# A change to a kernel

A Trainium2 kernel in raw Bass. Each change is traced through the code before it is run; then its result is given, and at the end why.

## The inputs

The reference program's inputs, by name, type and shape:

~~~text
L0_attn_a_x: float32 [32, 256, 128]
L0_attn_a_Wq: float32 [128, 128]
L0_attn_a_Wk: float32 [128, 128]
L0_attn_a_Wq2: float32 [128, 128]
L0_attn_a_Wk2: float32 [128, 128]
L0_attn_a_Wv: float32 [128, 128]
L0_attn_a_Wproj: float32 [128, 128]
L0_attn_b_W_charge: float32 [1, 128]
L0_attn_b_b_charge: float32 [1]
L0_attn_b_W_shell: float32 [64, 128]
L0_attn_b_b_shell: float32 [64]
L0_attn_b_omega: float32 [32, 64]
L0_attn_b_rff_bias: float32 [32]
L0_attn_b_W_combine: float32 [64, 320]
L0_attn_b_W_v: float32 [128, 128]
L0_attn_b_b_v: float32 [128]
L0_attn_b_W_out: float32 [128, 128]
L0_attn_b_b_out: float32 [128]
L0_attn_b_log_temp: float32 []
L0_ffn_centroids: float32 [8, 128]
L0_ffn_ln_g: float32 [128]
L0_ffn_ln_b: float32 [128]
L0_ffn_w1: float32 [8, 128, 512]
L0_ffn_b1: float32 [8, 512]
L0_ffn_w2: float32 [8, 512, 128]
L0_ffn_b2: float32 [8, 128]
~~~

## The kernel

This version passes the check below. Parts that the changes do not touch are left out, as marked.

~~~python
import math
from contextlib import ExitStack
import concourse.bass as bass
from concourse import mybir
F32 = mybir.dt.float32
BF16 = mybir.dt.bfloat16
I32 = mybir.dt.int32
U32 = mybir.dt.uint32
U16 = mybir.dt.uint16
ALU = mybir.AluOpType
ACT = mybir.ActivationFunctionType
AX = mybir.AxisListType
P = 128
D = 128
B, T = 32, 256
TOKENS = B * T
TILES = TOKENS // P
PER = T // P
# ... lines 19 to 24 left out
SLOTS = CAP // P
# ... lines 26 to 29 left out
GROUP = 4
PASSES = 8
CHUNKS = 8
CANDS = 15
# ... lines 34 to 38 left out
def wait_apart(eng, semaphore, value, passed):
    eng.wait_ge(semaphore, value)
    eng.sem_inc(passed, 1)
class Chain:
    def __init__(self, eng, sem):
        self.eng, self.sem, self.n = eng, sem, 0
    def __call__(self, ins):
        self.n += 1
        ins.then_inc(self.sem, 1)
        self.eng.wait_ge(self.sem, self.n)
# ... lines 49 to 56 left out
def build(nc, d):
    with ExitStack() as whole:
        def keep(name, shape, dt=F32):
            return whole.enter_context(nc.sbuf_tensor(name, shape, dt))
        k = {
# ... lines 62 to 65 left out
            "halves": keep("halves", [P, TILES, 6]),
# ... lines 67 to 109 left out
def load_constants(sp, d, k, cent_cleared):
    sp.dma_start(k["gain"][:], d["L0_ffn_ln_g"].rearrange("(d a) -> d a", a=1)).then_inc(k["norm_consts"], 16)
    sp.dma_start(k["bias"][:], d["L0_ffn_ln_b"].rearrange("(d a) -> d a", a=1)).then_inc(k["norm_consts"], 16)
    sp.wait_ge(cent_cleared, 1)
    sp.dma_start(k["cent"][:, 0:E], d["centroids_t"]).then_inc(k["norm_consts"], 16)
    for name in ("digits", "weight", "before", "lanes", "place", "eighth"):
        sp.dma_start(k[name][:], d["c_" + name]).then_inc(k["consts"], 16)
# ... lines 117 to 119 left out
    for dst, src in ((w_all[:, 0:SHELL], d["w_shell_t"]), (w_all[:, SHELL:SHELL + 1], d["w_charge_t"]),
# ... lines 121 to 128 left out
        sp.dma_start(dst, src).then_inc(k["b_consts"], 16)
def statistics(nc, sem, k, tag, twice=False):
    with ExitStack() as ctx:
        def sb(name, shape, dt=F32):
            return ctx.enter_context(nc.sbuf_tensor(f"{name}_{tag}", shape, dt))
        halves = k["halves"]
# ... lines 135 to 144 left out
        with nc.Block() as block:
            @block.vector
            def _(dve):
                link = Chain(dve, step)
                link(dve.memset(eps[:], EPS))
                link(dve.tensor_tensor(moment[:], halves[:, :, 2], halves[:, :, 5], ALU.add))
                link(dve.tensor_tensor(gap[:], halves[:, :, 1], halves[:, :, 4], ALU.subtract))
                link(dve.tensor_tensor(msum[:], halves[:, :, 1], halves[:, :, 4], ALU.add))
                link(dve.tensor_tensor(gap2[:], gap[:], gap[:], ALU.mult))
                dve.scalar_tensor_tensor(var[:], gap2[:], D / 4.0, moment[:], ALU.mult, ALU.add).then_inc(var_done, 1)
                dve.wait_ge(std_done, 1)
                link(dve.reciprocal(k["rstd"][:], std[:]))
                link(dve.scalar_tensor_tensor(k["shift"][:], msum[:], -0.5, k["rstd"][:], ALU.mult, ALU.mult))
                if twice:
                    link(dve.tensor_tensor(gap[:], var[:], k["rstd"][:], ALU.mult))
                    link(dve.tensor_tensor(var[:], gap[:], k["rstd"][:], ALU.mult))
                    dve.tensor_scalar(k["rstd_1"][:], k["rstd"][:], 1.0, None, ALU.add).then_inc(var_done, 1)
                    dve.wait_ge(std_done, 2)
                    link(dve.reciprocal(gap2[:], std[:]))
                    link(dve.tensor_tensor(k["rstd_2"][:], k["rstd"][:], gap2[:], ALU.mult))
                    link(dve.tensor_tensor(k["shift_2"][:], k["shift"][:], gap2[:], ALU.mult))
            @block.scalar
            def _(act):
                act.wait_ge(step, 1)
                for n in range(2 if twice else 1):
                    act.wait_ge(var_done, n + 1)
                    if n:
                        act.wait_ge(step, 9)
                    act.activation(std[:], var[:], ACT.Sqrt, bias=eps[:], scale=1.0 / D).then_inc(std_done, 1)
def attention_a(nc, sem, d, k):
    QUADS = H // 4
    HALVES = QUADS // 2
    KINDS = 2
    STEPS = 3 * HALVES
    GROUPS = [(0, 1, 0), (1, 1, 0), (0, 1, 1), (1, 1, 1), (0, 0, 0), (0, 0, 1)]
    LAG = 3
# ... lines 181 to 188 stand in the diff
            return ctx.enter_context(nc.sbuf_tensor(f"{name}_aa", shape, dt))
        def ps(name, shape):
            return ctx.enter_context(nc.psum_tensor(f"{name}_aa", shape, F32))
        w_qk = sb("w_qk", [P, 2, QUADS, KINDS, 32])
        w_v = sb("w_v", [P, D])
        w_proj = sb("w_proj", [P, D])
        rope = sb("rope", [P, PER, 2, DH])
        causal = sb("causal", [P, P])
        own = sb("own", [P, 4])
        xn = sb("xn", [P, PER, D])
        xn_t = sb("xn_t", [P, T])
        straight = sb("straight", [P, PER, 4 * H, DH])
        crossed = sb("crossed", [P, PER, 4 * H, DH])
        roped = sb("roped", [P, PER, 2, HALVES, P])
        q_t = [sb(f"q_t{i}", [P, HALVES, 4, T]) for i in range(2)]
        k_t = [sb(f"k_t{i}", [P, HALVES, T]) for i in range(2)]
        v = [sb(f"v{i}", [P, PER, QUADS * (4 * 32 + DH)]) for i in range(2)]
        first = [sb(f"first{i}", [P, 2, 4 * P]) for i in range(2)]
        patt = [sb(f"patt{i}", [P, 2, 4, P]) for i in range(LAG)]
        z_t = sb("z_t", [P, T])
        eps = sb("eps", [P, 1])
        warm = sb("warm", [P, 1])
        moment = sb("moment", [P, TILES])
        gap = sb("gap", [P, TILES])
        gap2 = sb("gap2", [P, TILES])
        msum = sb("msum", [P, TILES])
        var = sb("var", [P, TILES])
        std = sb("std", [P, TILES])
        p_first = [ps(f"p_first{i}", [P, 512]) for i in range(2)]
        p_second = [ps(f"p_second{i}", [P, 512]) for i in range(ROOMS)]
        p_turn = ps("p_turn", [P, 512])
        p_misc = ps("p_misc", [P, 512])
        p_z = ps("p_z", [P, 512])
        x_loaded = [sem(f"aa_x_loaded{q}") for q in range(SHARES)]
        ident_loaded = sem("aa_ident_loaded")
        cent_cleared = sem("aa_cent_cleared")
        eps_set = sem("aa_eps_set")
        halves_done = sem("aa_halves_done")
        moments_done = sem("aa_moments_done")
        gap2_done = sem("aa_gap2_done")
        var_done = sem("aa_var_done")
        std_done = sem("aa_std_done")
        rstd_done = sem("aa_rstd_done")
        shift_done = sem("aa_shift_done")
        weights = sem("aa_weights_loaded")
        cleared = sem("aa_values_cleared")
        own_done = sem("aa_own_rows_done")
        xn_done = sem("aa_xn_done")
        xt_done = sem("aa_xt_done")
        xt_copied = sem("aa_xt_copied")
        v_done = sem("aa_v_done")
        v_copied = sem("aa_v_copied")
        proj_done = sem("aa_projections_done")
        terms_done = sem("aa_rotation_terms_done")
        roped_done = sem("aa_roped_done")
        turned = sem("aa_turned")
        q_spread = sem("aa_queries_spread")
        k_copied = sem("aa_keys_copied")
        first_done = sem("aa_first_scores_done")
        second_done = sem("aa_second_scores_done")
        first_copied = sem("aa_first_scores_copied")
        patt_done = sem("aa_pattern_done")
        masked = sem("aa_masked")
        z_done = sem("aa_z_done")
        z_copied = sem("aa_z_copied")
        y_done = sem("aa_y_done")
        x_added = sem("aa_x_added")
        measured = sem("aa_x_measured")
        def plan(eng, turn):
            for g in range(SHARES):
                turn(g, g % 2, 3)
            with eng.Fori(0, (B - 3 - SHARES) // 2) as i:
                for par in range(2):
                    turn(2 * i + SHARES + par, (SHARES + par) % 2, 3)
            turn(B - 3, 1, 2)
            turn(B - 2, 0, 1)
            turn(B - 1, 1, 0)
        def at(n, count=1):
            return slice(n, n + count) if isinstance(n, int) else bass.ds(n, count)
        def later(g):
            return not isinstance(g, int) or g > 0
        with nc.Block() as block:
# ... lines 271 to 277 stand in the diff
            def _(pool):
                for t in v:
                    pool.memset(t[:], 0.0).then_inc(cleared, 1)
                pool.wait_ge(weights, 128)
                def add(g, t):
                    pool.wait_ge(terms_done, 3 * (PER * g + t + 1))
                    if later(g):
                        pool.wait_ge(turned, 2 * g)
                    pool.tensor_tensor(roped[:, t, :, :, :].rearrange("p s h e -> p (s h e)"), straight[:, t, :, :].rearrange("p s e -> p (s e)"),
                                       crossed[:, t, :, :].rearrange("p s e -> p (s e)"), ALU.add).then_inc(roped_done, 1)
                def mask(g, n):
                    for b in range(2):
                        pool.wait_ge(patt_done, 2 * (STEPS * g + n) + b + 1)
                        pool.tensor_tensor(patt[n % LAG][:, b, :, :], patt[n % LAG][:, b, :, :], causal[:, None, :].broadcast_to([P, 4, P]),
                                           ALU.mult).then_inc(masked, 1)
                add(0, 0)
                add(0, 1)
                add(1, 0)
                def turn(g, par, more):
                    if more:
                        add(g + 1, 1)
                    for n in DIAGONAL:
                        mask(g, n)
                    if more >= 2:
                        add(g + 2, 0)
                plan(pool, turn)
            @block.scalar
            def _(act):
                act.dma_start(k["ident"][:], d["c_ident"]).then_inc(ident_loaded, 16)
                for s in range(4):
                    side, kind = s // 2, s % 2
                    act.dma_start(w_qk[:, side, :, kind, :], d["w_qk"][:, s, :].rearrange("p (q e) -> p q e", q=QUADS)).then_inc(weights, 16)
                act.dma_start(rope[:], d["c_rope"]).then_inc(weights, 16)
                act.dma_start(w_v[:], d["w_v_t"]).then_inc(weights, 16)
                act.dma_start(causal[:], d["c_causal"]).then_inc(weights, 16)
                act.dma_start(w_proj[:], d["w_proj_t"]).then_inc(weights, 16)
# ... lines 314 to 325 stand in the diff
                        n = PER * g + t
                        act.activation(xn[:, t, :], k["x"][:, at(n), :].rearrange("p a e -> p (a e)"), ACT.Identity,
                                       bias=k["shift"][:, at(n)], scale=k["rstd"][:, at(n)]).then_inc(xn_done, 1)
                def copy_xt(g):
                    act.wait_ge(xt_done, g + 1)
                    if later(g):
                        act.wait_ge(v_done, g)
                    act.activation(xn_t[:], p_misc[:, 0:T], ACT.Identity).then_inc(xt_copied, 1)
                def copy_v(g, par):
                    act.wait_ge(v_done, g + 1)
                    for t in range(PER):
                        spread = v[par][:, t, :].rearrange("p (q r) -> p q r", q=QUADS)[:, :, 0:4 * 32]
                        act.activation(spread.rearrange("p q (c w) -> p q c w", c=4)[:, :, :, 0:DH],
                                       p_misc[:, T + t * P:T + (t + 1) * P].rearrange("p (q c e) -> p q c e", q=QUADS, e=DH),
                                       ACT.Identity).then_inc(v_copied, 1)
                def spread_queries(g, par, pads):
                    act.wait_ge(turned, 2 * g + 1)
                    for j in pads:
                        act.activation(q_t[par][:, :, j, :], p_turn[:, :].rearrange("p (h q) -> p h q", h=HALVES), ACT.Identity,
                                       scale=own[:, j:j + 1]).then_inc(q_spread, 1)
                def copy_keys(g, par):
                    act.wait_ge(turned, 2 * g + 2)
                    act.activation(k_t[par][:], p_turn[:, :].rearrange("p (h q) -> p h q", h=HALVES), ACT.Identity).then_inc(k_copied, 1)
                def copy_first(g, n):
                    for b in range(2):
                        unit = 2 * (STEPS * g + n) + b
                        act.wait_ge(first_done, unit + 1)
                        if later(g) or n >= 2:
                            act.wait_ge(patt_done, unit - 3)
                        act.activation(first[n % 2][:, b, :], p_first[b][:], ACT.Identity).then_inc(first_copied, 1)
                def copy_z(g):
# ... lines 357 to 365 left out
                act.wait_ge(own_done, 1)
                copy_v(0, 0)
                spread_queries(0, 0, range(4))
                copy_xt(1)
                copy_keys(0, 0)
                normalise(2)
                def turn(g, par, more):
                    copy_first(g, 0)
                    copy_first(g, 1)
                    if later(g):
                        copy_z(g - 1)
                    copy_first(g, 2)
                    if more:
                        copy_v(g + 1, 1 - par)
                        spread_queries(g + 1, 1 - par, (0, 1))
                    copy_first(g, 3)
                    if more:
                        spread_queries(g + 1, 1 - par, (2, 3))
                    copy_first(g, 4)
                    if more:
                        copy_keys(g + 1, 1 - par)
                    if more >= 2:
                        copy_xt(g + 2)
                    copy_first(g, 5)
                    if more >= 3:
                        normalise(g + 3)
                    if isinstance(g, int) and g + 1 < SHARES:
                        deviations(g + 1)
                plan(act, turn)
                copy_z(B - 1)
            @block.vector
# ... lines 397 to 408 stand in the diff
                    dve.tensor_tensor(msum[:, part], means[:, :, 0], means[:, :, 1], ALU.add).then_inc(moments_done, 1)
                    dve.wait_ge(moments_done, 3 * q + 3)
                    dve.tensor_tensor(gap2[:, part], gap[:, part], gap[:, part], ALU.mult).then_inc(gap2_done, 1)
# ... lines 412 to 422 stand in the diff
                dve.tensor_reduce(own[:], k["ident"][:].rearrange("p (r j e) -> p j r e", r=4, j=4), AX.XY, ALU.add).then_inc(own_done, 1)
                dve.wait_ge(weights, 128)
                def rotate(g, t):
                    dve.wait_ge(proj_done, PER * g + t + 1)
                    if later(g):
                        dve.wait_ge(roped_done, PER * (g - 1) + t + 1)
                    src = p_turn[:, :].rearrange("p (s e) -> p s e", e=DH)
                    dve.tensor_tensor(straight[:, t, :, :], src, rope[:, t, 0, None, :].broadcast_to([P, 4 * H, DH]),
                                      ALU.mult).then_inc(terms_done, 1)
                    for a in range(2):
                        here, there = slice(a * DH // 2, (a + 1) * DH // 2), slice((1 - a) * DH // 2, (2 - a) * DH // 2)
                        dve.tensor_tensor(crossed[:, t, :, there], src[:, :, here], rope[:, t, 1, None, here].broadcast_to([P, 4 * H, DH // 2]),
                                          ALU.mult).then_inc(terms_done, 1)
                def product(g, n):
                    for b in range(2):
                        unit = 2 * (STEPS * g + n) + b
                        dve.wait_ge(first_copied, unit + 1)
                        dve.wait_ge(second_done, unit + 1)
                        if b == 0 and (later(g) or n >= LAG):
                            dve.wait_ge(z_done, STEPS * g + n - LAG + 1)
                        dve.tensor_tensor(patt[n % LAG][:, b, :, :].rearrange("p h q -> p (h q)"), p_second[(2 * n + b) % ROOMS][:],
                                          first[n % 2][:, b, :], ALU.mult).then_inc(patt_done, 1)
                def add_x(g):
                    dve.wait_ge(y_done, g + 1)
                    xs = k["x"][:, at(PER * g, PER), :]
                    dve.scalar_tensor_tensor(xs, p_misc[:, 0:T].rearrange("p (t e) -> p t e", t=PER), 1.0 / (DH * DH),
                                             xs, ALU.mult, ALU.add).then_inc(x_added, 1)
                    dve.wait_ge(x_added, g + 1)
                    for t in range(PER):
                        dve.bn_stats(k["halves"][:, at(PER * g + t), :].rearrange("p a s -> p (a s)"),
                                     k["x"][:, at(PER * g + t), :].rearrange("p a e -> p (a e)")).then_inc(measured, 1)
                rotate(0, 0)
# ... lines 455 to 473 stand in the diff
                plan(dve, turn)
                add_x(B - 1)
            @block.tensor
            def _(pe):
                pe.wait_ge(ident_loaded, 16)
                pe.wait_ge(weights, 128)
                def turn_xn(g):
                    pe.wait_ge(xn_done, PER * g + PER)
                    if later(g):
                        pe.wait_ge(v_copied, PER * g)
                    if not isinstance(g, int) or g > 2:
                        pe.wait_ge(x_added, g - 2)
                    for t in range(PER):
                        mm = pe.transpose(p_misc[:, t * P:(t + 1) * P], xn[:, t, :], k["ident"][:])
                    mm.then_inc(xt_done, 1)
                def projection(g, t):
                    pe.wait_ge(xt_copied, g + 1)
                    if t:
                        pe.wait_ge(terms_done, 3 * (PER * g + 1))
                    elif later(g):
                        pe.wait_ge(k_copied, g)
                    for c in range(4):
                        mm = pe.matmul(p_turn[32 * c:32 * c + 32, :], xn_t[:, t * P + 32 * c:t * P + 32 * c + 32],
                                       w_qk[:].rearrange("p s q n e -> p (s q n e)"), start=True, stop=True)
                    mm.then_inc(proj_done, 1)
                def values(g):
                    pe.wait_ge(xt_copied, g + 1)
                    for t in range(PER):
                        for c in range(4):
                            mm = pe.matmul(p_misc[32 * c:32 * c + 32, T + t * P:T + (t + 1) * P],
                                           xn_t[:, t * P + 32 * c:t * P + 32 * c + 32], w_v[:], start=True, stop=True)
# ... lines 505 to 514 left out
                def scores(g, par, n):
# ... lines 516 to 522 left out
                    for kind in range(KINDS):
                        for b in range(2):
                            rows = slice(32 * (2 * b + kind), 32 * (2 * b + kind) + 32)
# ... lines 526 to 549 left out
                def output(g):
                    pe.wait_ge(z_copied, g + 1)
                    pe.wait_ge(v_copied, PER * min(g + 3, B) if isinstance(g, int) else PER * g + 3 * PER)
# ... lines 553 to 565 left out
                def turn(g, par, more):
                    scores(g, par, 0)
                    if later(g):
                        z(g - 1, 1 - par, 4)
                    if more:
                        projection(g + 1, 1)
                    scores(g, par, 1)
                    if later(g):
                        z(g - 1, 1 - par, 5)
                    if more:
                        values(g + 1)
                    scores(g, par, 2)
                    z(g, par, 0)
                    if more:
                        turn_side(g + 1, 0)
                    scores(g, par, 3)
                    z(g, par, 1)
                    if later(g):
                        output(g - 1)
                    scores(g, par, 4)
                    z(g, par, 2)
                    if more:
                        turn_side(g + 1, 1)
                    if more >= 2:
                        turn_xn(g + 2)
                    scores(g, par, 5)
                    z(g, par, 3)
                    if more >= 2:
                        projection(g + 2, 0)
                plan(pe, turn)
                z(B - 1, 1, 4)
                z(B - 1, 1, 5)
                output(B - 1)
def normalise_for_experts(nc, sem, d, k, norm_rows, layer):
# ... lines 600 to 602 left out
    with ExitStack() as ctx:
# ... lines 604 to 628 left out
        def plan(eng, turn):
            for g in range(steps):
                turn(g, g % NB, g // NB)
        def at(n, count=1):
            return slice(n, n + count) if isinstance(n, int) else bass.ds(n, count)
        with nc.Block() as block:
            @block.sync
            def _(sp):
                for counter in (copied, scored, scores_copied, scores_turned, placed):
                    sp.sem_inc(counter, 2)
                for counter in stored:
                    sp.sem_inc(counter, ROOM)
                sp.sem_inc(turned, NB)
                def turn(g, b, i):
                    sp.wait_ge(norm_done, GROUP * g + GROUP)
                    sp.dma_start(rows[:, at(GROUP * g, GROUP), :], norm[b][:]).then_inc(stored[b], 16)
                plan(sp, turn)
                for counter in stored:
                    sp.wait_ge(counter, ROOM + 16 * (steps // NB))
            @block.vector
            def _(dve):
                def turn(g, b, i):
                    dve.wait_ge(stored[b], ROOM + 16 * i)
                    dve.wait_ge(turned, g + 1)
                    for j in range(GROUP):
                        n = GROUP * g + j
                        dve.tensor_scalar(norm[b][:, j, :], k["x"][:, at(n), :].rearrange("p a e -> p (a e)"), k["rstd_2"][:, at(n)],
                                          k["shift_2"][:, at(n)], ALU.mult, ALU.add).then_inc(norm_done, 1)
                    if g >= NB:
                        place(g - NB, b)
# ... lines 659 to 676 left out
            def _(pe):
# ... lines 678 to 690 left out
                def turn(g, b, i):
                    if not isinstance(g, int) or g < steps - 1:
                        turn_rows(g + 1, b + 1)
                    pe.wait_ge(copied, g + 3)
                    pe.wait_ge(scores_copied, g + 1)
                    for j in range(GROUP):
                        mm = pe.matmul(p_sc[b % 2][32 * j:32 * j + 32, 0:P], k["cent"][:], norm_t[b % 2][:, j, :], start=True, stop=True)
                    mm.then_inc(scored, 1)
                    if g >= 2:
                        turn_scores(g - 2, b % 2)
# ... lines 701 to 708 left out
                def turn(g, b, i):
                    act.wait_ge(turned, g + NB + 1)
                    act.wait_ge(scored, g + 1)
                    act.activation(norm_t[b % 2][:], p_t[b % 2][:, :].rearrange("p (j q) -> p j q", j=GROUP),
                                   ACT.Identity, bias=k["bias"][:, 0:1], scale=k["gain"][:, 0:1]).then_inc(copied, 1)
                    if g:
                        copy_scores(g - 1)
# ... lines 716 to 721 left out
def experts(nc, sem, d, k, norm_rows, ffn_rows, layer):
# ... lines 723 to 728 left out
    with ExitStack() as ctx:
# ... lines 730 to 733 left out
        digits, weight, before = k["digits"], k["weight"], k["before"]
# ... lines 735 to 744 left out
        count = sb("count", [P, CANDS])
# ... lines 746 to 752 left out
        ahead = sb("ahead", [P, 1])
# ... lines 754 to 825 left out
        def plan(eng, turn):
            for e in range(E + 2):
                turn(e, e % 2, e // 2)
        def does(e):
            if not isinstance(e, int):
# ... lines 831 to 840 left out
        with nc.Block() as block:
            @block.sync
            def _(sp):
                def store_x():
                    for q in range(parts):
                        tiles = slice(q * TILES // parts, (q + 1) * TILES // parts)
                        sp.wait_ge(x_done, (q + 1) * TILES // parts)
                        sp.dma_start(ffn_rows.rearrange("(n p) d -> p n d", p=P)[:, tiles, :], k["x"][:, tiles, :]).then_inc(x_stored, 16)
                def turn(e, par, half):
                    if isinstance(e, int) and e >= E:
                        return
                    at = bass.ds(e, 1) if not isinstance(e, int) else slice(e, e + 1)
                    w1_src = d["L0_ffn_w1"][at, :, :].rearrange("a p f -> (a p) f")
                    w2_src = d["L0_ffn_w2"][at, :, :].rearrange("a (p c) n -> (a p) c n", c=FC)
                    b1_src = d["L0_ffn_b1"][at, :].rearrange("a (p c) -> (a p) c", c=FC)
                    b2_src = d["L0_ffn_b2"][at, :].broadcast_to([P, D])
                    if not isinstance(e, int) or e > 1:
                        sp.wait_ge(y_copied, 2 * e - 2)
                    sp.dma_start(w1[par][:], w1_src).then_inc(wl[par], 16)
                    sp.dma_start(w2[par][:], w2_src).then_inc(wl[par], 16)
                    sp.dma_start(b1[par][:], b1_src).then_inc(wl[par], 16)
                    sp.dma_start(b2[par][:], b2_src).then_inc(wl[par], 16)
                    if e == 1:
                        store_x()
                plan(sp, turn)
            @block.vector
            def _(dve):
# ... lines 868 to 882 left out
                def listing(l, par):
# ... lines 884 to 905 left out
                    def tiles():
                        if not isinstance(l, int) or l > 0:
# ... lines 908 to 911 left out
                    def lane_chunk(c):
                        if c == 0 and (not isinstance(l, int) or l > 0):
# ... lines 914 to 929 left out
                def turn(e, par, half):
# ... lines 931 to 939 left out
                    if isinstance(e, int) and e >= E:
                        return
                    at = bass.ds(e, 1) if not isinstance(e, int) else slice(e, e + 1)
# ... lines 943 to 958 left out
                    for n in range(PASSES):
# ... lines 960 to 962 left out
                        for part in range(2):
                            mine = keys[:, part * TILES // 2:(part + 1) * TILES // 2].rearrange("p (a n w) -> p a n w", a=1, w=WIDE)
                            dve.tensor_tensor(reach[:, part, :, :].rearrange("p c (n w) -> p c n w", w=WIDE),
# ... lines 966 to 968 left out
                        if n == HALF:
                            note(dve.tensor_scalar(level[:], high_of[:], high_limit[:, 0:1], None, ALU.is_equal))
                            dve.wait_ge(tops_counted, e + 1)
                            link(dve.tensor_reduce(ahead[:], p_rank[:, 3 * TILES:4 * TILES], AX.X, ALU.add))
                            link(dve.tensor_scalar(wanted[:], ahead[:], -1.0, float(CAP), ALU.mult, ALU.add))
# ... lines 974 to 976 left out
                        link(dve.tensor_reduce(count[:], p_cnt[:, 0:SPAN * CANDS].rearrange("p (c n) -> p c n", c=CANDS), AX.X, ALU.add))
                        if j > 1:
                            dve.wait_ge(prefixed, PREFIXES * e + (HALF - 2) * (n // HALF) + j - 1)
                        link(dve.scalar_tensor_tensor(passed[:], count[:], wanted[:, 0:1] if low else float(CAP),
# ... lines 981 to 1006 left out
            def _(pe):
                pe.wait_ge(consts, 16 * 6)
                pe.wait_ge(sv, SETUP)
                def turn(e, par, half):
                    seek, lists, compute = does(e)
                    c = e - 2
                    rest = compute and (not isinstance(e, int) or c > 0)
                    def turn_rows(h):
# ... lines 1015 to 1017 left out
                        if not isinstance(e, int) or c > 0 or h > 0:
# ... lines 1019 to 1029 left out
                    def down(t, c=c, par=par):
                        pe.wait_ge(gelu_done, 8 * c + (4 if t < 4 else 8))
                        if t % 4 == 0 and (not isinstance(c, int) or c > 0):
# ... lines 1033 to 1056 left out
                    def rank_chosen(l, lpar):
                        pe.wait_ge(chosen_done, l + 1)
                        if not isinstance(l, int) or l > 0:
# ... lines 1060 to 1070 left out
                    if isinstance(e, int) and e == E + 1:
# ... lines 1072 to 1116 left out
            def _(act):
# ... lines 1118 to 1121 left out
                def turn(e, par, half):
                    _, _, compute = does(e)
                    if not compute:
                        return
                    c = e - 2
                    later = not isinstance(e, int) or c > 0
                    def copy_rows(h):
                        act.wait_ge(rt_done, 2 * c + h + 1)
                        if later:
                            act.wait_ge(up_done, 8 * c)
                        act.activation(rows_t[:, h * 512:(h + 1) * 512], p_t[:], ACT.Identity, bias=k["bias"][:, 0:1],
                                       scale=k["gain"][:, 0:1]).then_inc(rt_copied, 1)
                    def gelu(m):
                        f, h = m % FC, m // FC
                        act.wait_ge(up_done, 8 * c + m + 1)
                        if later:
                            act.wait_ge(down_done, 2 * c)
                        act.wait_ge(wl[par], 64 * half)
                        act.activation(hid[:, f, h * 512:(h + 1) * 512], p_h[m % 2][:], ACT.Gelu_apprx_tanh,
                                       bias=b1[par][:, f:f + 1]).then_inc(gelu_done, 1)
                    def copy_y(h, c, par):
                        act.wait_ge(down_done, 2 * c + h + 1)
                        if c >= 2:
                            act.wait_ge(scattered[par], 16 * SLOTS * (c // 2))
                        act.activation(yb[par][:, 4 * h:4 * h + 4, :], p_y[h][:, :].rearrange("p (t n) -> p t n", n=D),
                                       ACT.Identity).then_inc(y_copied, 1)
                    for h in range(2):
                        if later:
                            copy_y(h, c - 1, 1 - par)
                        copy_rows(h)
                    for m in range(8):
                        gelu(m)
                    if isinstance(e, int) and e == E + 1:
                        copy_y(0, c, par)
                        copy_y(1, c, par)
                plan(act, turn)
            @block.gpsimd
            def _(pool):
                pool.wait_ge(consts, 16 * 6)
                def gather(l, lpar):
                    if not isinstance(l, int) or l > 1:
# ... lines 1163 to 1167 left out
                def scatter(c, par, half, h):
                    part = slice(h * SLOTS // 2, (h + 1) * SLOTS // 2)
# ... lines 1170 to 1172 left out
                    for j in range(part.start, part.stop):
# ... lines 1174 to 1176 left out
                def turn(e, par, half):
                    _, lists, compute = does(e)
                    if compute and (not isinstance(e, int) or e > 2):
                        for h in range(2):
                            scatter(e - 3, 1 - par, half, h)
                    if lists:
                        gather(lists[0], 1 - par)
                    for l in lists[1:]:
                        gather(l, par)
                    if isinstance(e, int) and e == E + 1:
                        for h in range(2):
                            scatter(e - 2, par, half, h)
# ... lines 1189 to 1191 left out
def load_rows(nc, sem, k, rows_dram):
# ... lines 1193 to 1197 left out
    with nc.Block() as block:
        @block.sync
        def _(sp):
            for g in range(steps):
                sp.dma_start(k["x"][:, g * per:(g + 1) * per, :], rows[:, g * per:(g + 1) * per, :]).then_inc(loaded[g], 16)
        @block.vector
        def _(dve):
            for g in range(steps):
                dve.wait_ge(loaded[g], 16)
                for n in range(g * per, (g + 1) * per):
                    dve.bn_stats(k["halves"][:, n, :], k["x"][:, n, :]).then_inc(measured, 1)
# ... lines 1209 to 1218 left out
def features(nc, d, k, sem, values, phases, powers, decay):
# ... lines 1220 to 1222 left out
    with ExitStack() as ctx:
# ... lines 1224 to 1252 left out
        product = sem("fe_weight_product")
# ... lines 1254 to 1263 left out
        def plan(eng, turn):
            with eng.Fori(0, steps // 2 - 1) as i:
# ... lines 1266 to 1269 left out
        def at(n, count=1):
            return slice(n, n + count) if isinstance(n, int) else bass.ds(n, count)
        with nc.Block() as block:
            @block.sync
            def _(sp):
                for counter in (*copied, *turned, *made, ss_done):
                    sp.sem_inc(counter, ROOM)
                sp.sem_inc(kept, ROOM + 4)
            @block.tensor
            def _(pe):
                pe.wait_ge(loaded, 16 * 18)
                pe.matmul(p_w[:, 0:RFF], w_shell[:], omega_t[:], start=True, stop=True).then_inc(product, 1)
                pe.matmul(p_w[:, RFF:2 * RFF], b_shell[:], omega_t[:], start=True, stop=True).then_inc(product, 1)
# ... lines 1283 to 1290 left out
                def turn(g, par, i, more):
                    if more:
                        turn_rows(g + 1, 1 - par, i + par)
                    pe.wait_ge(copied[par], ROOM + i + 1)
                    pe.wait_ge(kept, ROOM + 4 * g)
                    for j in range(GROUP):
                        mm = pe.matmul(p_f[par][j // 2][:, (j % 2) * 256:(j % 2) * 256 + W], a_t[par][:, j, :], w_all[:],
                                       start=True, stop=True)
                    mm.then_inc(made[par], 1)
                plan(pe, turn)
            @block.scalar
            def _(act):
# ... lines 1303 to 1315 left out
                def turn(g, par, i, more):
                    if more:
                        normalise(g + 1, 1 - par, i + par)
                    act.wait_ge(turned[par], ROOM + i + 1)
                    act.wait_ge(made[par], ROOM + i)
                    act.activation(a_t[par][:], p_t[par][:, :].rearrange("p (j q) -> p j q", j=GROUP),
                                   ACT.Identity).then_inc(copied[par], 1)
# ... lines 1323 to 1327 left out
                for n in range(2):
                    part = slice(n * TILES // 2, (n + 1) * TILES // 2)
                    act.wait_ge(arg_done, n + 1)
                    link(act.activation(phases[:, part, 1, :], arg[:, part, :], ACT.Sin, scale=-TURN))
                    link(act.activation(size[:, part, :], arg[:, part, :], ACT.Abs))
                    link(act.activation(phases[:, part, 0, :], size[:, part, :], ACT.Sin, bias=quarter[:], scale=-TURN))
            @block.vector
            def _(dve):
                link = Chain(dve, step)
                dve.wait_ge(product, 2)
# ... lines 1338 to 1346 left out
                def turn(g, par, i, more):
                    dve.wait_ge(made[par], ROOM + i + 1)
                    for half in range(2):
                        part = at(GROUP * g + 2 * half, 2)
                        src = p_f[par][half][:, :].rearrange("p (t w) -> p t w", t=2)
                        dve.tensor_tensor(feat[:, part, :], src[:, :, 0:FEAT],
                                          b_all[:, None, 0:FEAT].broadcast_to([P, 2, FEAT]), ALU.add).then_inc(kept, 1)
                        dve.tensor_tensor(values[:, part, :], src[:, :, FEAT:W],
                                          b_all[:, None, FEAT:W].broadcast_to([P, 2, D]), ALU.add).then_inc(kept, 1)
                    dve.wait_ge(kept, ROOM + 4 + 4 * g + 4)
                    shell = feat[:, at(GROUP * g, GROUP), 0:SHELL]
                    dve.wait_ge(ss_done, ROOM + g)
                    dve.tensor_tensor(sq[:], shell, shell, ALU.mult).then_inc(squared, 1)
                    dve.wait_ge(squared, g + 1)
                    dve.tensor_reduce(ss[:, at(GROUP * g, GROUP)], sq[:], AX.X, ALU.add).then_inc(ss_done, 1)
# ... lines 1362 to 1365 left out
                for n in range(2):
                    part = slice(n * TILES // 2, (n + 1) * TILES // 2)
                    link(dve.tensor_tensor(proj[:, part, :], feat[:, part, SHELL + 1:FEAT],
                                           ss[:, part, None].broadcast_to([P, TILES // 2, RFF]), ALU.mult))
                    link(dve.tensor_tensor(proj[:, part, :], proj[:, part, :], b_rff[:, None, :].broadcast_to([P, TILES // 2, RFF]), ALU.add))
                    link(dve.tensor_scalar(turns[:, part, :], proj[:, part, :], ROUND, None, ALU.add))
                    link(dve.scalar_tensor_tensor(proj[:, part, :], turns[:, part, :], ROUND, proj[:, part, :], ALU.subtract, ALU.subtract))
                    dve.tensor_scalar(arg[:, part, :], proj[:, part, :], -0.5, 0.5, ALU.max, ALU.min).then_inc(arg_done, 1)
# ... lines 1374 to 1378 left out
def attend(nc, d, k, sem, values, phases, powers, decay):
    KC = 3
    with ExitStack() as ctx:
# ... lines 1382 to 1430 left out
        def plan(eng, turn):
            turn(0, 0)
            with eng.Fori(0, (B - 4) // 2) as i:
                turn(2 * i + 1, 1)
                turn(2 * i + 2, 0)
            for g in range(B - 3, B):
                turn(g, g % 2)
        def there(g):
            return not isinstance(g, int) or 0 <= g < B
        def at(n, count=1):
            return slice(n, n + count) if isinstance(n, int) else bass.ds(n, count)
        with nc.Block() as block:
            @block.sync
            def _(sp):
                for counter in (tpt_copied, phi_copied, pt_copied, o_copied):
                    sp.sem_inc(counter, ROOM)
                for counter in (tpt_done, l_done, x_done, pt_done, y_done, s_done):
                    sp.sem_inc(counter, 2 * PER)
                for counter in (o_done, r_done):
                    sp.sem_inc(counter, 2)
# ... lines 1451 to 1472 left out
                def turn(g, par):
                    if there(g + 2):
                        products(g + 2, par)
                    if there(g + 1):
                        values_and_bias(g + 1, 1 - par)
                plan(pool, turn)
            @block.tensor
            def _(pe):
# ... lines 1481 to 1524 left out
                def turn(g, par):
                    if there(g + 1):
                        combine(g + 1, 1 - par)
                    if there(g + 2):
                        turn_products(g + 2, par)
                    turn_probs(g, par)
                    if there(g + 1):
                        scores(g + 1, 1 - par)
                    if there(g - 1):
                        output(g - 1, 1 - par)
                    mix(g, par)
                plan(pe, turn)
                output(B - 1, 1)
            @block.scalar
            def _(act):
# ... lines 1540 to 1548 left out
                def exponentials(g, par):
# ... lines 1550 to 1552 left out
                    for t in range(PER):
                        cols = slice(0, P) if t == 0 else slice(P, 384)
# ... lines 1555 to 1563 left out
                def turn(g, par):
                    exponentials(g, par)
                    if there(g + 1):
                        copy_phi(g + 1, 1 - par)
                    if there(g + 2):
                        copy_products(g + 2, par)
                    copy_o(g, par)
                plan(act, turn)
            @block.vector
            def _(dve):
# ... lines 1574 to 1584 left out
                def add(g, par):
# ... lines 1586 to 1594 left out
                    for t in range(PER):
                        dve.wait_ge(x_done, 2 * PER + 2 * g + t + 1)
                        dve.bn_stats(k["halves"][:, at(PER * g + t), :].rearrange("p a s -> p (a s)"),
                                     k["x"][:, at(PER * g + t), :].rearrange("p a e -> p (a e)")).then_inc(measured, 1)
                logits(0, 0)
                def turn(g, par):
                    copy_probs(g, par)
                    if there(g + 1):
                        logits(g + 1, 1 - par)
                    if there(g - 1):
                        add(g - 1, 1 - par)
                plan(dve, turn)
                add(B - 1, 1)
# ... lines 1608 to 1661 left out
def kernel(**inputs):
# ... lines 1663 to 1672 left out
    handles["out"] = nc.dram_tensor("out", (B, T, D), F32, kind="ExternalOutput").ap()
# ... lines 1674 to 1676 left out
~~~

## The check

Each version is built for the chip and then run in the instruction-level simulator with its race detector on. The run must end, and the outputs must be finite and agree with the reference within bounds. A version can fail by a data race, a semaphore race, a deadlock, NaN or inf, wrong values, a read of memory that it has not written, or a refusal by the build. The simulator fills memory that was never written with NaN and refuses most reads of bytes that still belong to an earlier tile.

## Change 1, to the kernel above

~~~diff
--- before.py
+++ after.py
@@ -181,8 +181,8 @@
     DIAGONAL = [n for n, (keys, queries, half) in enumerate(GROUPS) if keys == queries]
     MASKS = len(DIAGONAL)
     ROOMS = 3
-    EDGES = (0, 8, 22, 36, 50, TILES)
-    SHARES = len(EDGES) - 1
+    SHARE = 8
+    SHARES = TILES // SHARE
     x_dram = d["L0_attn_a_x"].rearrange("b (t p) d -> p (b t) d", p=P)
     with ExitStack() as ctx:
         def sb(name, shape, dt=F32):
@@ -271,7 +271,9 @@
             @block.sync
             def _(sp):
                 for q in range(SHARES):
-                    part = slice(EDGES[q], EDGES[q + 1])
+                    part = slice(SHARE * q, SHARE * q + SHARE)
+                    if q == 1:
+                        sp.wait_ge(weights, 16 * 8)
                     sp.dma_start(k["x"][:, part, :], x_dram[:, part, :]).then_inc(x_loaded[q], 16)
                 load_constants(sp, d, k, cent_cleared)
             @block.gpsimd
@@ -314,12 +316,12 @@
                 act.wait_ge(eps_set, 1)
                 act.activation(warm[:], eps[:], ACT.Sqrt)
                 def deviations(q):
-                    part = slice(EDGES[q], EDGES[q + 1])
+                    part = slice(SHARE * q, SHARE * q + SHARE)
                     act.wait_ge(var_done, q + 1)
                     act.activation(std[:, part], var[:, part], ACT.Sqrt, bias=eps[:], scale=1.0 / D).then_inc(std_done, 1)
                 def normalise(g):
-                    if isinstance(g, int) and PER * g < TILES and g <= SHARES + 2:
-                        act.wait_ge(shift_done, next(q for q in range(SHARES) if PER * g < EDGES[q + 1]) + 1 if g < SHARES + 2 else SHARES)
+                    if isinstance(g, int) and g <= SHARES + 2:
+                        act.wait_ge(shift_done, PER * g // SHARE + 1 if g < SHARES + 2 else SHARES)
                     if later(g):
                         act.wait_ge(xt_done, g)
                     for t in range(PER):
@@ -397,12 +399,14 @@
             def _(dve):
                 dve.memset(eps[:], EPS).then_inc(eps_set, 1)
                 dve.memset(k["cent"][:], 0.0).then_inc(cent_cleared, 1)
+                def measure(q, n, count):
+                    if n == 0:
+                        dve.wait_ge(x_loaded[q], 16)
+                    for i in range(SHARE * q + n, SHARE * q + n + count):
+                        dve.bn_stats(k["halves"][:, i, :], k["x"][:, i, :]).then_inc(halves_done, 1)
                 def variances(q):
-                    part = slice(EDGES[q], EDGES[q + 1])
-                    dve.wait_ge(x_loaded[q], 16)
-                    for n in range(EDGES[q], EDGES[q + 1]):
-                        dve.bn_stats(k["halves"][:, n, :], k["x"][:, n, :]).then_inc(halves_done, 1)
-                    dve.wait_ge(halves_done, EDGES[q + 1])
+                    part = slice(SHARE * q, SHARE * q + SHARE)
+                    dve.wait_ge(halves_done, SHARE * q + SHARE)
                     means, sums = k["halves"][:, part, 1::3], k["halves"][:, part, 2::3]
                     dve.tensor_tensor(gap[:, part], means[:, :, 0], means[:, :, 1], ALU.subtract).then_inc(moments_done, 1)
                     dve.tensor_tensor(moment[:, part], sums[:, :, 0], sums[:, :, 1], ALU.add).then_inc(moments_done, 1)
@@ -412,11 +416,12 @@
                     dve.wait_ge(gap2_done, q + 1)
                     dve.scalar_tensor_tensor(var[:, part], gap2[:, part], D / 4.0, moment[:, part], ALU.mult, ALU.add).then_inc(var_done, 1)
                 def norms(q):
-                    part = slice(EDGES[q], EDGES[q + 1])
+                    part = slice(SHARE * q, SHARE * q + SHARE)
                     dve.wait_ge(std_done, q + 1)
                     dve.reciprocal(k["rstd"][:, part], std[:, part]).then_inc(rstd_done, 1)
                     dve.wait_ge(rstd_done, q + 1)
                     dve.scalar_tensor_tensor(k["shift"][:, part], msum[:, part], -0.5, k["rstd"][:, part], ALU.mult, ALU.mult).then_inc(shift_done, 1)
+                measure(0, 0, SHARE)
                 variances(0)
                 norms(0)
                 dve.wait_ge(ident_loaded, 16)
@@ -455,19 +460,25 @@
                 rotate(0, 1)
                 rotate(1, 0)
                 def turn(g, par, more):
+                    ahead = isinstance(g, int) and g + 1 < SHARES
                     product(g, 0)
                     if more:
                         rotate(g + 1, 1)
-                    product(g, 1)
                     if isinstance(g, int) and 0 < g < SHARES:
                         norms(g)
+                    product(g, 1)
+                    if ahead:
+                        measure(g + 1, 0, 3)
                     product(g, 2)
-                    if isinstance(g, int) and g + 1 < SHARES:
-                        variances(g + 1)
+                    if ahead:
+                        measure(g + 1, 3, 3)
                     product(g, 3)
                     if later(g):
                         add_x(g - 1)
                     product(g, 4)
+                    if ahead:
+                        measure(g + 1, 6, 2)
+                        variances(g + 1)
                     product(g, 5)
                     if more >= 2:
                         rotate(g + 2, 0)
~~~

### Trace

1. Hunks in order.
- H1: `EDGES` is removed; `SHARE = 8`, `SHARES = TILES // SHARE` = 64 // 8 = 8 (was 5). Touches the length of `x_loaded`, `plan`, and every test on `SHARES`.
- H2 (sync): shares of 8 tiles; `sp.wait_ge(weights, 16 * 8)` before share 1.
- H3 (scalar): `deviations` slices `std`, `var` by `SHARE`; `normalise` waits on `shift_done` by a new formula.
- H4 (vector): `bn_stats` moves into `measure(q, n, count)`; `variances` waits `halves_done >= 8q + 8`.
- H5: `norms` slices `rstd`, `shift` by `SHARE`; `measure(0, 0, SHARE)` precedes `variances(0)`.
- H6 (vector `turn`): `norms(g)` moves before `product(g, 1)`; three `measure` calls; `variances(g + 1)` moves behind `product(g, 4)`.

2. `plan` with `SHARES` = 8. Static turns are g = 0..7, with par = g % 2. The loop count is `(B - 3 - SHARES) // 2` = (32 - 3 - 8) // 2 = 21 // 2 = 10. The loop runs g = 2i + 8 + par: i = 0 gives 8, 9; i = 5 gives 18, 19; i = 9 gives 26, 27. The parities (8 + par) % 2 match g % 2. Then come `turn(B - 3, 1, 2)` = 29, 30 and 31. Turn 28 is issued on no engine. With `SHARES` = 5 the count was 24 // 2 = 12, g = 5..28, with no gap. The floor division now drops one turn: 31 turns in place of 32.

3. Does the missing turn starve a wait? Scalar `turn(29)` opens with `copy_first(29, 0)`: unit = 2 * (STEPS * 29 + 0) + 0, and `act.wait_ge(first_done, unit + 1)`. `turn` uses steps n = 0..5 and `GROUPS` has 6 entries, so STEPS = 6 and the wait is for 349. The increments of `first_done` lie in the left-out body of `scores`, so the finding is sought on printed counters.

4. Pool `turn(29, 1, 2)` opens with `add(30, 1)`: `pool.wait_ge(terms_done, 3 * (PER * g + t + 1))` = 3 * (60 + 1 + 1) = 186. Each `rotate` increments `terms_done` 3 times. The prologue has 3 rotates. Turns 0..27 have 2 each, 56. Turn 29 (more = 2) has 2, turn 30 (more = 1) has 1, turn 31 has none. The total is 62 rotates, or 186, but only if all of them run. `rotate(31, 1)` in turn 30 waits `roped_done >= PER * 30 + 2` = 62. Pool has done 3 + 56 = 59 adds before `add(30, 1)`, and it is blocked there until 186. So that last rotate cannot run, and pool never passes its wait.

5. The vector engine stops still earlier. `product(29, 0)`, b = 0, waits `first_copied >= 349`. `copy_first` increments it twice per call and 12 times per turn, so it is 28 * 12 = 336 after turn 27. The next increment is in `copy_first(29, 0)`, which also waits `patt_done >= unit - 3` = 345. `patt_done` is incremented only in `product`, 12 per turn, so it is 336 after turn 27, and its next increment stands behind the wait for `first_copied >= 349`. Scalar waits on vector and vector waits on scalar. Both waits and both increments are printed, and the cycle holds on every schedule. It is met after turn 27, so an earlier fault would outrank it. The steps below look for one.

6. H2, the new wait on `weights`. The scalar queue issues 4 + 4 = 8 DMAs of 16 each, total 128, with no wait before them. The wait is for the full total, equal to the `weights, 128` of pool, vector and tensor. The Trainium skill, "DMA: Bandwidth & Descriptors", warns that partial counts of a shared DMA semaphore prove nothing about which bytes landed; 128 needs all eight DMAs complete. `load_constants` is only delayed. No cycle forms.

7. `measure` coverage. Share q reads tiles 8q + 0..2, 3..5, 6..7. Each share has its own `x_loaded[q]`, waited at n == 0, and the vector sequencer passes that wait before the n = 3 and n = 6 calls. `halves_done` reaches 8 after the prologue, 16 in turn 0, 64 in turn 6. `variances(q)` waits 8q + 8, the full count at that point, which fences its reads of `halves`. Operands are SBUF fp32 on the vector engine, `[P, 6]` out of `[P, 128]`.

8. Neighbours of `measure`: `add_x(g - 1)` rewrites `x` and `halves` of tiles 2g - 2, 2g - 1. In turn 1 these are tiles 0, 1 against measured tiles 16..23; in turn 6, tiles 10, 11 against 56..63. The ranges are disjoint. The earlier reads of a rewritten tile's `halves` were in `variances` of share (2g - 2) // 8, whose `gap2` line waits `moments_done >= 3q + 3` on the same engine before any later turn.

9. Does `deviations(g + 1)` block? It ends scalar turn g and waits `var_done >= g + 2`. `variances(g + 1)` follows `product(g, 4)`, which needs `copy_first(g, 4)`, earlier in the scalar turn. `product(g, 5)` needs `copy_first(g, 5)`, also before `deviations`. `norms(g)` follows `product(g, 0)` and `rotate(g + 1, 1)` and waits `std_done >= g + 1`, raised at the end of scalar turn g - 1, which precedes the `copy_first(g, 0)` that `product(g, 0)` already needed. It cannot stall for ever.

10. `normalise` waits. For g = 0..3 the value is 1, for g = 4..7 it is 2, for g = 8, 9 it is 3, and g = 10 waits 8.
- `normalise(4)` is in scalar turn 1 after `copy_first(1, 5)`; `norms(1)` comes early in vector turn 1 and gives 2.
- `normalise(8)` in turn 5 needs 3, given in turn 2.
- `normalise(10)` in turn 7 needs 8; `norms(7)` runs in vector turn 7 (0 < 7 < 8) after `deviations(7)` of turn 6, and depends on nothing late in scalar turn 7.
- Loop calls, g + 3 = 11..30, have no wait and follow the wait for 8, which covers all 64 columns of `rstd` and `shift`. `shift` is written after `rstd_done`, and `rstd` after `std_done`, `var_done`, `halves_done` and `x_loaded`, so the reads of `x` are ordered after its load.

11. Accesses before the stop in turn 29. Scalar blocks at its first wait, vector and pool likewise. The tensor engine begins `scores(29, 1, 0)`; its waits are in left-out lines and are not judged here. Three more semaphores are allocated; the total cannot be formed from the printed lines. No buffer grows.

12. Weighing. The load, statistics and `shift_done` changes close in steps 6 to 10. The one certain fault is the dropped turn 28: scalar needs `patt_done >= 345` and vector needs `first_copied >= 349`, both counters stand at 336, and each engine holds the other's increment. The kernel is raw Bass, so the build is expected to accept it. The run should stop at turn 29 with the engines waiting for ever, before any output is compared.

Verdict before the run: it deadlocks (chance of passing: 2 in 100).

### Result

The version deadlocked.

~~~text
DeadlockException: Deadlock detected!
simulate(): machine quiescent with 5 timeline(s) still parked — deadlock:
  Core 0: ACT waits for PE, PE waits for ACT.
  The program has branches, so an instruction said to be still to come may never run.
  Core 0: ACT is stuck at I-1336 (EventSemaphore, just before kernel.py:357): aa_first_scores_done (Sem135) is 336 and must be >= 349. PE I-4266 (Matmult, kernel.py:540) would add 1, but comes 1 instruction after I-4265, where PE is stuck; 35 more instructions would add to it.
  Core 0: PE is stuck at I-4265 (EventSemaphore, just before kernel.py:540): aa_queries_spread (Sem133) is 116 and must be >= 120. ACT I-1360 (Activation, kernel.py:346) would add 1, but comes 16 instructions after I-1336, where ACT is stuck; 7 more instructions would add to it.
  Core 0: SP is stuck at I-4696 (EventSemaphore, just after kernel.py:129): barrier_Pool_Activation_PE_DVE_SP_release (Sem97) is 0 and must be >= 1. PL I-4699 (EventSemaphore, just before kernel.py:55) would add 4, but comes 33 instructions after I-429, where PL is stuck; 19 more instructions would add to it.
  Core 0: DVE is stuck at I-2429 (EventSemaphore, just before kernel.py:448): aa_first_scores_copied (Sem137) is 336 and must be >= 349. ACT I-1337 (Activation, kernel.py:357) would add 1, but comes 1 instruction after I-1336, where ACT is stuck; 35 more instructions would add to it.
  ... the rest is left out
~~~

## Trying a fix

Step 2 found it: turn 28 is dropped. ACT's `aa_first_scores_done` and DVE's `aa_first_scores_copied` both stop at 336 = 12 * 28 and need 349; PE's `aa_queries_spread` stops at 116 = 4 + 4 * 28 and needs 120. `plan` must peel one turn more when the remainder is odd.

~~~diff
--- before.py
+++ after.py
@@ -256,9 +256,10 @@
         measured = sem("aa_x_measured")
         def plan(eng, turn):
-            for g in range(SHARES):
+            head = SHARES + (B - 3 - SHARES) % 2
+            for g in range(head):
                 turn(g, g % 2, 3)
-            with eng.Fori(0, (B - 3 - SHARES) // 2) as i:
+            with eng.Fori(0, (B - 3 - head) // 2) as i:
                 for par in range(2):
-                    turn(2 * i + SHARES + par, (SHARES + par) % 2, 3)
+                    turn(2 * i + head + par, (head + par) % 2, 3)
             turn(B - 3, 1, 2)
             turn(B - 2, 0, 1)
~~~

`head` becomes 9, so the static turns are 0 to 8 and ten loop passes give 9 to 28, with 29 to 31 after them. The buffer parities match. Turn 8 runs neither `norms` nor `measure`, and `normalise(11)` follows the wait for all 8 shares. No semaphore or buffer is added. The risk left is a race or wrong value that the deadlock hid, likely small after the trace's other steps. Chance of passing: 90 in 100.

The patched version passed the check.

The run confirms that the patch cures the fault: 32 turns run and the outputs agree. It does not prove each hunk alone, and the patched version was not run on a chip. Nothing of the change is given up; turn 8 is unrolled as well. The extra turn could also be peeled behind the loop, as `turn(B - 4, 0, 3)`. The printed counts `steps // 2 - 1` and `(B - 4) // 2` do not use `SHARES`.

## Why change 1 failed

The rule comes from the code: `plan` issues the loop's turns in pairs, and the waits on the per-turn counters are computed from g, as if every earlier turn had run. With a head of `SHARES` turns and a tail that starts at `B - 3`, the span `B - 3 - SHARES` therefore has to be even. With `SHARES` = 5 it was 24, which protected these lines before the change.

A chip would hang too (not run): the Trainium skill, "Debugging Trainium Hangs", lists unsatisfiable semaphore waits as a cause of hangs.

The trace in hindsight. Step 2 decided it. Step 5's "Scalar waits on vector" is false of where the run stops. Scalar parks one wait earlier, on the tensor engine, at `first_done`, and never reaches the `patt_done` wait; step 11 had scalar at its first wait. The needs that steps 5 and 12 count are right: had `first_done` reached 349, scalar would have stopped at `patt_done` >= 345 all the same. Steps 3 and 11 left the tensor engine's side to left-out lines, and the message supplies it: that engine waits for the scalar engine's query spreads. The lines cleared in steps 6 to 10 stand in the patched version, which passed, and that settles them for the simulator only.

To carry over. When a change alters a constant that sets the static head of a loop unrolled by two, list the g values of head, loop and tail with the new number, and check that the floor division leaves no turn out.
